# A change to a kernel

A Trainium2 kernel in raw Bass. Each change is traced through the code before it is run; then its result is given, and at the end why.

## The inputs

From the reference program:

~~~python
kernel_name = 'mk_flamingo_gated_d4_seqx_r8_42c45b'
~~~

The reference program's inputs, by name, type and shape:

~~~text
x: float32 [32, 128, 128]
ctx_1024: float32 [32, 128, 128]
mask_Bx1x1xS2_ik0: int32 [32, 1, 1, 128]
mask_1x1xSxS2_ff0: float32 [1, 1, 128, 128]
g_xattn: float32 [4]
g_ffn: float32 [4]
L0_xattn_Wq: float32 [128, 128]
L0_xattn_bq: float32 [128]
L0_xattn_Wk: float32 [128, 128]
L0_xattn_bk: float32 [128]
L0_xattn_Wv: float32 [128, 128]
L0_xattn_bv: float32 [128]
L0_xattn_Wo: float32 [128, 128]
L0_xattn_bo: float32 [128]
L0_ffn_router_w: float32 [8, 128]
L0_ffn_router_b: float32 [8]
L0_ffn_expert_weights: float32 [8, 128, 128]
L1_xattn_w_q: float32 [1024, 128]
L1_xattn_w_k: float32 [1024, 128]
L1_xattn_w_v: float32 [1024, 128]
L1_xattn_w_o: float32 [128, 1024]
L1_ffn_Wr: float32 [128, 8]
L1_ffn_W1: float32 [8, 128, 512]
L1_ffn_b1: float32 [8, 512]
L1_ffn_W2: float32 [8, 512, 128]
L1_ffn_b2: float32 [8, 128]
L2_xattn_Wq: float32 [128, 128]
L2_xattn_bq: float32 [128]
L2_xattn_Wk: float32 [128, 128]
L2_xattn_bk: float32 [128]
L2_xattn_Wv: float32 [128, 128]
L2_xattn_bv: float32 [128]
L2_xattn_Wo: float32 [128, 128]
L2_xattn_bo: float32 [128]
L2_ffn_rW1: float32 [128, 256]
L2_ffn_rb1: float32 [256]
L2_ffn_rW2: float32 [256, 4]
L2_ffn_rb2: float32 [4]
L2_ffn_We1: float32 [4, 128, 512]
L2_ffn_be1: float32 [4, 512]
L2_ffn_We2: float32 [4, 512, 128]
L2_ffn_be2: float32 [4, 128]
L3_xattn_Wq: float32 [128, 128]
L3_xattn_bq: float32 [128]
L3_xattn_Wk: float32 [128, 128]
L3_xattn_bk: float32 [128]
L3_xattn_Wv: float32 [8, 8]
L3_xattn_bv: float32 [8]
L3_xattn_Wo: float32 [128, 8]
L3_xattn_bo: float32 [128]
L3_ffn_w1: float32 [512, 128]
L3_ffn_conv_w: float32 [512, 1, 3]
L3_ffn_conv_b: float32 [512]
L3_ffn_w2: float32 [128, 512]
~~~

## The kernel

This version passes the check below. Parts that the changes do not touch are left out, as marked.

~~~python
import numpy as np
import concourse.bass as bass
from concourse import mybir
from contextlib import ExitStack
F32 = mybir.dt.float32
BF16 = mybir.dt.bfloat16
I32 = mybir.dt.int32
ALU = mybir.AluOpType
ACT = mybir.ActivationFunctionType
X_AXIS = mybir.AxisListType.X
NB, S, D = 32, 128, 128
NP = NB // 2
P = 128
# ... lines 14 to 20 left out
def wait(eng, sem, value):
    if isinstance(value, int) and value <= 0:
        return
    eng.wait_ge(sem, value)
def walk(eng, body):
    for b in (-2, -1, 0, 1):
        body(b, b % 2, b, b // 2)
    with eng.Fori(1, NB // 2 - 1) as i:
        for u in range(2):
            body(i * 2 + u, u, None, i)
    for b in (NB - 2, NB - 1):
        body(b, b % 2, b, b // 2)
def pairs(eng, body, n=NB):
    for b in (0, 1):
        body(b, b, 0)
    with eng.Fori(1, n // 2) as i:
        for u in range(2):
            body(i * 2 + u, u, i)
def ahead(eng, first, second, n=NB, lead=1):
# ... lines 40 to 52 left out
def inside(fixed, low, high=NB - 1):
    return fixed is None or low <= fixed <= high
class Chain:
    def __init__(self, eng, sem):
        self.eng, self.sem, self.count = eng, sem, 0
    def __call__(self, ins):
        self.count += 1
        ins.then_inc(self.sem, 1)
        self.eng.wait_ge(self.sem, self.count)
def cols(t, b, n):
    return t[:, bass.ds(b * n, n)]
class Loads:
    def __init__(self, nc, name):
        self.sem, self.total = nc.alloc_semaphore(f"loaded_{name}"), 0
# ... lines 67 to 70 left out
    st.small = {}
# ... lines 72 to 74 left out
        st.small[layer] = dict(w_q=tile("w_q", [P, D]), w_k=tile("w_k", [P, D]), w_v=tile("w_v", [P, D]),
                               w_o=tile("w_o", [P, D]),
                               b_q=tile("b_q", [P, 1]), b_k=tile("b_k", [P, 1]), b_v=tile("b_v", [P, D]),
                               b_o=tile("b_o", [P, D]))
    st.linear = dict(w_e=sb("w_e_f0", [P, 8, D]), w_r=sb("w_r_f0", [P, 8]), b_r=sb("b_r_f0", [P, 8]))
    st.wide = dict(w_q=sb("w_q_1", [P, H * DKW]), w_k=sb("w_k_1", [P, H * DKW]), w_v=sb("w_v_1", [P, H * DKW]),
                   w_o=sb("w_o_1", [P, H // 2, D]))
    st.capacity = dict(w_r=sb("w_r_f1", [P, 8]), b1=sb("b1_f1", [P, 8, 4]), b2=sb("b2_f1", [P, 8]))
    st.gelu = dict(r_w1=sb("r_w1_f2", [P, 2 * D]), r_w2=sb("r_w2_f2", [P, 2, 4]), r_b1=sb("r_b1_f2", [P, 2]),
                   r_b2=sb("r_b2_f2", [P, 4]), w1=sb("w1_f2", [P, 4, 512]), w2=sb("w2_f2", [P, 4, 4, D]),
                   b1=sb("b1_f2", [P, 16]), b2=sb("b2_f2", [P, 4 * D]))
    st.conv = dict(w1=sb("w1_f3", [P, 512]), w2=sb("w2_f3", [P, 512]), taps=sb("taps_f3", [P, 3, 512]),
                   conv_b=sb("conv_b_f3", [P, 512]),
                   w_tap=sb("w_tap_f3", [P, 3, 512]), w2_int=sb("w2_int_f3", [P, 4, D], BF16),
                   bias3=sb("bias3_f3", [P, 512], BF16), out_scale=sb("out_scale_f3", [P, 1]))
    st.loads = {n: Loads(nc, n) for n in ("attn0", "linear", "wide", "capacity", "attn2", "gelu", "attn3", "conv")}
# ... lines 91 to 142 left out
        def sem(n):
            return nc.alloc_semaphore(n)
        x_in, g_in, zeroed, consts = [sem(f"x_in{c}") for c in range(4)], sem("g_in"), sem("zeroed"), sem("consts")
        w_zero, swapped = sem("w_zero"), sem("swapped")
        block = ctx.enter_context(nc.Block())
        chunk = NB // 4
        @block.sync
        def _(sp):
            for c in range(4):
                sp.dma_start(st.x[:, c * chunk * D:(c + 1) * chunk * D].rearrange("p (b d) -> p b d", d=D),
                             arg["x"][c * chunk:(c + 1) * chunk].rearrange("b p d -> p b d")).then_inc(x_in[c], 16)
            sp.wait_ge(w_zero, 1)
            load_small(st, arg, sp, 0)
            load_linear(st, arg, sp)
# ... lines 157 to 195 left out
        def _(act):
            act.dma_start(st.gates[:, 0:4], arg["g_xattn"].partition_broadcast(P)).then_inc(g_in, 16)
            act.dma_start(st.gates[:, 4:8], arg["g_ffn"].partition_broadcast(P)).then_inc(g_in, 16)
            act.wait_ge(g_in, 32)
            nc.scalar.activation(st.tanh_g[:, :], st.gates[:, :], ACT.Tanh)
        @block.vector
        def _(dve):
            dve.wait_ge(consts, 1)
            nc.vector.tensor_copy(st.identb[:, :], st.ident[:, :])
            for c in range(4):
                dve.wait_ge(x_in[c], 16)
                for b in range(c * chunk, (c + 1) * chunk):
                    nc.vector.bn_stats(cols(st.stats, b, 6), cols(st.x, b, D))
            nc.vector.tensor_reduce(st.hmask4[:, :], st.hmask[:, :].rearrange("p (g j) -> p j g", j=4), axis=X_AXIS, op=ALU.add)
            nc.vector.tensor_reduce(st.ident32[:, :], st.ident[:, :].rearrange("p (g t) -> p t g", t=32), axis=X_AXIS, op=ALU.add)
def norm_scalars(nc, st, ctx, tag):
    chain, var_ready, std_ready, rstd_ready = (nc.alloc_semaphore(f"{n}_{tag}")
                                               for n in ("ln_chain", "ln_var", "ln_std", "ln_rstd"))
    s6 = st.stats[:, :].rearrange("p (b s) -> p b s", s=6)
    def on_vector(dve):
        link = Chain(dve, chain)
# ... lines 217 to 237 left out
def attention_small(nc, st, arg, layer, mask=None, select=False):
    GW = GB * S
    KV0, TQ0 = (4, NG) if select else (EARLY, 1)
    with ExitStack() as ctx:
        def sb(n, shape, dt=F32):
            return ctx.enter_context(nc.sbuf_tensor(f"{n}_{layer}", shape, dt))
        def ps(n, width, dt=F32):
            return ctx.enter_context(nc.psum_tensor(f"{n}_{layer}", [P, width], dt))
        def sem(n):
            return nc.alloc_semaphore(f"{n}_{layer}")
# ... lines 248 to 252 left out
        v_pad, spread, ones_pad, ones_b, own_rows = st.v_pad, st.spread, st.ones_pad, st.ones_b, st.own_rows
# ... lines 254 to 288 left out
        block = ctx.enter_context(nc.Block())
        gate = st.tanh_g[:, layer:layer + 1]
        scale = 1.0 / np.sqrt(float(DK))
        tiled = mask == "pairs"
        def real(b):
            return 0 <= b < NB
# ... lines 295 to 304 left out
        def _(sp):
            for c in range(NG):
                wait(sp, s["v_done"], c - 3)
                sp.dma_start(ctx_t[:, c % 4, :].rearrange("p (b k) -> p b k", b=GB),
                             arg["ctx_t"][c * GB:(c + 1) * GB].rearrange("b d k -> d b k")).then_inc(ctx_in[c % 4], 16)
# ... lines 310 to 345 left out
                p.tensor_copy(high, neg).then_inc(s["split"], 1)
                pool.wait_ge(s["split"], 3 * b + 1)
                p.tensor_tensor(left, neg, high, ALU.subtract).then_inc(s["split"], 1)
                pool.wait_ge(s["split"], 3 * b + 2)
                p.tensor_copy(mid, left).then_inc(s["split"], 1)
# ... lines 351 to 505 left out
            def project_out(b):
                if not real(b):
                    return
                pe.wait_ge(s["heads_ready"], b + 1)
                nc.tensor.matmul(heads[b % 2][:, 0:D], heads_t[:, b % 2, :], w_o[:, :], start=True, stop=True) \
                    .then_inc(s["y_done"], 1)
# ... lines 512 to 578 left out
            def exponents(b, pair):
                if not real(b):
                    return
                act.wait_ge(s["st_done"], 2 * b + pair + 1)
                wait(act, s["sums_done"], b - 1)
                bias = {"bias": key_cols[:, b:b + 1]} if mask == "keys" else {}
                nc.scalar.activation(probs[:, b % 2, pair, :], turned[:, :], ACT.Exp, **bias).then_inc(s["exp_done"], 1)
# ... lines 586 to 600 left out
        def _(dve):
# ... lines 602 to 604 left out
            def normalise(c):
                wait(dve, s["xt_done"], c - 1)
                for u in range(GB):
                    b = c * GB + u
                    last = v.tensor_scalar(xn[:, c % 2, u * D:(u + 1) * D], cols(st.x, b, D), cols(st.mean, b, 1),
                                           cols(st.rstd, b, 1), ALU.subtract, ALU.mult)
                last.then_inc(s["xn_done"], 1)
# ... lines 612 to 653 left out
            def add_result(b):
# ... lines 655 to 658 left out
                xb = cols(st.x, b, D)
# ... lines 660 to 678 left out
class Feed:
    def __init__(self, nc, st, ctx, tag, banks):
        self.nc, self.st, self.banks = nc, st, banks
        self.xn = ctx.enter_context(nc.sbuf_tensor(f"xn_{tag}", [P, 2, 2 * D], F32))
        self.xn_t = ctx.enter_context(nc.sbuf_tensor(f"xn_t_{tag}", [P, 2, 2 * S], F32))
        self.xn_done, self.xt_done, self.xnt_done = (
            nc.alloc_semaphore(f"{n}_{tag}") for n in ("xn_done", "xt_done", "xnt_done"))
# ... lines 686 to 688 left out
    def normalise(self, p, r):
        st = self.st
        for u in range(2):
            last = self.nc.vector.tensor_scalar(
                self.xn[:, r, u * D:(u + 1) * D], st.x[:, bass.ds(p * 2 * D + u * D, D)],
                st.mean[:, bass.ds(p * 2 + u, 1)], st.rstd[:, bass.ds(p * 2 + u, 1)], ALU.subtract, ALU.mult)
        return last
# ... lines 696 to 702 left out
    def scalar(self, act, p, r, base, out=None):
# ... lines 704 to 709 left out
        def sb(n, width):
            return ctx.enter_context(nc.sbuf_tensor(f"{n}_{tag}", [P, width], F32))
# ... lines 712 to 757 left out
def linear_experts(nc, st, arg):
    E, EPS = 8, 1e-10
    with ExitStack() as ctx:
        def sb(n, shape, dt=F32):
            return ctx.enter_context(nc.sbuf_tensor(f"{n}_f0", shape, dt))
        def ps(n):
            return ctx.enter_context(nc.psum_tensor(f"{n}_f0", [P, 512], F32))
        def sem(n):
            return nc.alloc_semaphore(f"{n}_f0")
# ... lines 767 to 769 left out
        bank = [ps(f"bank{i}") for i in range(8)]
        xt_ps, xt_ps2, logits = bank[0], bank[1], bank[2]
        direct = [[bank[4], bank[5]], [bank[0], bank[1]]]
        scaled = [[bank[6], bank[7]], [bank[2], bank[3]]]
        const, logit_done, direct_done, scaled_done, z_done, x_done, weights_done, chain = (
# ... lines 775 to 780 left out
        block = ctx.enter_context(nc.Block())
# ... lines 782 to 785 left out
        def _(sp):
            load_later_stages(st, arg, sp)
        @block.gpsimd
        def _(pool):
            router.pool(pool).then_inc(const, 1)
            def fold(p, r, half):
# ... lines 792 to 799 left out
                for u in range(2):
                    pool.wait_ge(folded[u], p * 2 + 2)
                    pool.wait_ge(summed[u], p * 4 + 4)
                    xb = st.x[:, bass.ds(p * 2 * D + u * D, D)]
# ... lines 804 to 835 left out
        def _(act):
# ... lines 837 to 840 left out
            def weigh(p, r, half):
                for u in range(2):
                    act.wait_ge(scaled_done, p * 2 + (u + 1))
                    wait(act, x_done, p * 2 + (u - 3))
                    for e in range(4):
                        last = nc.scalar.activation(z[:, r, u, e * D:(e + 1) * D], scaled[r][u][:, e * D:(e + 1) * D], ACT.Copy,
                                                    scale=weight_of(p, u, 4 + e))
# ... lines 848 to 850 left out
        def _(dve):
# ... lines 852 to 874 left out
            def add_experts(p, r, half):
                for e in range(4):
                    for u in range(2):
# ... lines 878 to 881 left out
                        xb = st.x[:, bass.ds(p * 2 * D + u * D, D)]
# ... lines 883 to 892 left out
def capacity_experts(nc, st, arg):
    E, HID, CAP = 8, 512, int(S / 8 * 1.25)
    WR = 4
    EC, HC, NS = E * CAP, HID // P, NB * CAP
    HALF = NS // 2
    with ExitStack() as ctx:
        def sb(n, shape, dt=F32):
            return ctx.enter_context(nc.sbuf_tensor(f"{n}_f1", shape, dt))
        def ps(n):
            return ctx.enter_context(nc.psum_tensor(f"{n}_f1", [P, 512], F32))
        def sem(n):
            return nc.alloc_semaphore(f"{n}_f1")
# ... lines 905 to 914 left out
        xt_ps, logits = ps("xt_ps"), ps("logits")
        bank = [ps(f"bank{i}") for i in range(6)]
# ... lines 917 to 924 left out
        block = ctx.enter_context(nc.Block())
        w1_d, w2_d = arg["L1_ffn_W1"], arg["L1_ffn_W2"]
        @block.sync
        def _(sp):
            for e in range(E):
                wait(sp, y_done, 2 * (e - WR + 1))
                sp.dma_start(w1[:, e % WR, :], w1_d[e]).then_inc(w_sem[e % WR], 16)
                sp.dma_start(w2[:, e % WR, :, :], w2_d[e].rearrange("(c p) d -> p c d", p=P)).then_inc(w_sem[e % WR], 16)
        @block.gpsimd
        def _(pool):
            for c in range(CAP):
                nc.gpsimd.memset(iota[:, c:c + 1], float(c))
            router.pool(pool).then_inc(const, 1)
            def pair_copy(p, r, half):
                wait(pool, row_done, p - 1)
                nc.gpsimd.tensor_copy(y_pair[:, r, :], y_slots[:, bass.ds(p * 2, 2), :, :].rearrange("p u e c -> p (u e c)")) \
                    .then_inc(yb_done, 1)
            pool.wait_ge(y_copied, 2 * E)
            pairs(pool, pair_copy, NP)
# ... lines 944 to 1009 left out
        def _(act):
# ... lines 1011 to 1024 left out
            for e in range(E):
                wait(act, y_done, 2 * (e - 1))
                for c in range(HC):
                    for h in range(2):
                        act.wait_ge(h_done, k + 1)
                        nc.scalar.activation(hidden[:, e % 2, c, h * HALF:(h + 1) * HALF], bank[k % 4][:, 0:HALF], ACT.Relu,
                                             bias=b1[:, e, c:c + 1]).then_inc(h_copied, 1)
                        k += 1
            def row_copy(p, r, half):
                act.wait_ge(row_done, p + 1)
                wait(act, out_done, p - 1)
                for u in range(2):
                    nc.scalar.activation(y_rows[:, r, u, :, :].rearrange("p a d -> p (a d)"), bank[2 * r + u][0:EC // 2, 0:2 * P],
                                         ACT.Copy)
                    nc.scalar.activation(scatter[:, r, u, :, :].rearrange("p a d -> p (a d)"),
                                         bank[2 * r + u][0:EC // 2, 2 * P:4 * P], ACT.Copy).then_inc(row_copied, 1)
            pairs(act, row_copy, NP)
        @block.vector
        def _(dve):
# ... lines 1044 to 1047 left out
            dve.wait_ge(const, 1)
            dve.wait_ge(st.loads["capacity"].sem, st.loads["capacity"].total)
            dve.wait_ge(logit_done, NP)
            router.vector(dve, link, logits, None)
            dve.sem_inc(count_done, 1)
# ... lines 1053 to 1064 left out
            def gather_feed(p, r, half):
                wait(dve, xs_done, p - 1)
                feed.normalise(p, r).then_inc(feed.xn_done, 1)
                selection(p, r).then_inc(sel_done, 1)
            dve.wait_ge(feed.xt_done, NP)
            pairs(dve, gather_feed, NP)
            for e in range(E):
                for h in range(2):
                    dve.wait_ge(y_done, 2 * e + h + 1)
                    v.tensor_scalar(y_slots[:, h * NB // 2:(h + 1) * NB // 2, e, :],
                                    bank[4 + h][:, 0:HALF].rearrange("p (b c) -> p b c", c=CAP), b2[:, e:e + 1], None,
                                    ALU.add).then_inc(y_copied, 1)
            def gated_selection(p, r):
# ... lines 1078 to 1080 left out
                v.tensor_tensor(select_g[:, r, :].rearrange("p (e c) -> p e c", c=CAP),
                                select[:, r, :].rearrange("p (e c) -> p e c", c=CAP),
                                cols(gate, p, 2 * E).unsqueeze(2).to_broadcast([P, 2 * E, CAP]), ALU.mult).then_inc(selg_done, 1)
            def residual(p, r):
                dve.wait_ge(out_done, p + 1)
                xp = cols(st.x, p, 2 * D)
                v.tensor_tensor(xp, bank[4 + r][:, 0:2 * D], xp, ALU.add).then_inc(x_scaled, 1)
                dve.wait_ge(x_scaled, p + 1)
                for u in range(2):
                    v.bn_stats(st.stats[:, bass.ds(p * 12 + u * 6, 6)], st.x[:, bass.ds(p * 2 * D + u * D, D)])
# ... lines 1091 to 1097 stand in the diff
        st.conv[n] for n in "w1 w2 taps conv_b w_tap w2_int bias3 out_scale".split())
    part = sb("part", [P, HID], BF16)
    w_sum, w_mean, w_inv = sb("w_sum", [P, 2]), sb("w_mean", [P, 2]), sb("w_inv", [P, 2])
    sums, tot_done = nc.alloc_semaphore("sums_cw"), nc.alloc_semaphore("tot_done_cw")
    def tensor(pe):
        pe.wait_ge(sums, 1)
        nc.tensor.matmul(tot[:, 0:2], st.ones[:, :], w_sum[:, :], start=True, stop=True).then_inc(tot_done, 1)
    def vector(dve, link):
        v = nc.vector
        dve.wait_ge(st.loads["conv"].sem, st.loads["conv"].total)
        link(v.tensor_reduce(w_sum[:, 0:1], w1[:, :], axis=X_AXIS, op=ALU.add, apply_absolute_value=True))
        link(v.tensor_reduce(w_sum[:, 1:2], w2[:, :], axis=X_AXIS, op=ALU.add, apply_absolute_value=True))
        dve.sem_inc(sums, 1)
        dve.wait_ge(tot_done, 1)
        link(v.tensor_scalar(w_mean[:, :], tot[:, 0:2], 1.0 / (HID * D), 1e-5, ALU.mult, ALU.max))
        link(v.reciprocal(w_inv[:, :], w_mean[:, :]))
        for k, w in enumerate((w1, w2)):
            link(v.tensor_scalar(w[:, :], w[:, :], w_inv[:, k:k + 1], MAGIC, ALU.mult, ALU.add))
            link(v.tensor_scalar(w[:, :], w[:, :], MAGIC - 1.0, MAGIC + 1.0, ALU.max, ALU.min))
# ... lines 1117 to 1123 stand in the diff
            if k == 0:
                link(v.tensor_scalar(bias3[:, :], part[:, :], row, None, ALU.mult))
            else:
                link(v.scalar_tensor_tensor(out=bias3[:, :], in0=part[:, :], scalar=row, in1=bias3[:, :],
                                            op0=ALU.mult, op1=ALU.add))
            link(v.tensor_tensor(conv_b[:, :], conv_b[:, :], part[:, :], ALU.subtract))
    return tensor, vector
def gelu_experts(nc, st, arg):
    E, HID, BLK = 4, 512, 4
    HC, NBLK, BT = HID // P, NB // 4, 4 * S
    with ExitStack() as ctx:
        def sb(n, shape, dt=F32):
            return ctx.enter_context(nc.sbuf_tensor(f"{n}_f2", shape, dt))
        def ps(n):
            return ctx.enter_context(nc.psum_tensor(f"{n}_f2", [P, 512], F32))
        def sem(n):
            return nc.alloc_semaphore(f"{n}_f2")
        r_w1, r_w2, r_b1, r_b2, w1, w2, b1, b2 = (st.gelu[n] for n in "r_w1 r_w2 r_b1 r_b2 w1 w2 b1 b2".split())
        loaded, n_loaded = st.loads["gelu"].sem, st.loads["gelu"].total
        xn_all = sb("xn_all", [P, NB * S])
# ... lines 1144 to 1146 left out
        xt_ps, logits = ps("xt_ps"), ps("logits")
        hb = [ps(f"hb{i}") for i in range(4)]
        yb = [ps("yb0"), ps("yb1")]
        (const, xn_copied, r_done, r_gelu, logit_done, h_done, h_gelu, y_done, y_biased, x_sem, chain) = (
            sem(n) for n in "const xn_copied r_done r_gelu logit_done h_done h_gelu y_done y_biased x_sem chain".split())
# ... lines 1152 to 1155 left out
        block = ctx.enter_context(nc.Block())
        @block.gpsimd
        def _(pool):
            router.pool(pool).then_inc(const, 1)
# ... lines 1160 to 1218 left out
        def _(act):
# ... lines 1220 to 1234 left out
            def gelu(k):
                for e in range(E):
                    m = k * E + e
                    wait(act, y_done, m - 1)
                    for c in range(HC):
                        act.wait_ge(h_done, m * HC + (c + 1))
# ... lines 1241 to 1246 left out
        def _(dve):
# ... lines 1248 to 1252 left out
            dve.wait_ge(const, 1)
# ... lines 1254 to 1258 left out
            def add_block(k):
                for e in range(E):
                    m = k * E + e
                    dve.wait_ge(y_done, m + 1)
                    wait(dve, x_sem, m * BLK - BLK)
                    v.tensor_tensor(y_sum[:, e % 2, :].rearrange("p (j d) -> p j d", d=D),
                                    yb[e % 2][:, :].rearrange("p (j d) -> p j d", d=D),
                                    b2[:, e * D:(e + 1) * D].unsqueeze(1).to_broadcast([P, BLK, D]), ALU.add).then_inc(y_biased, 1)
                    dve.wait_ge(y_biased, m + 1)
                    if not (isinstance(m, int) and m == 0):
                        dve.wait_ge(x_sem, m * BLK)
                    for j in range(BLK):
                        xb = st.x[:, bass.ds(k * BT + j * D, D)]
                        v.scalar_tensor_tensor(out=xb, in0=y_sum[:, e % 2, j * D:(j + 1) * D],
                                               scalar=weight[:, bass.ds(k * BLK * E + (j * E + e), 1)], in1=xb,
                                               op0=ALU.mult, op1=ALU.add).then_inc(x_sem, 1)
                dve.wait_ge(x_sem, k * E * BLK + E * BLK)
                for j in range(BLK):
                    v.bn_stats(st.stats[:, bass.ds(k * BLK * 6 + j * 6, 6)], st.x[:, bass.ds(k * BT + j * D, D)])
# ... lines 1278 to 1288 stand in the diff
        def sem(n):
            return nc.alloc_semaphore(f"{n}_f3")
# ... lines 1291 to 1437 stand in the diff
    with ExitStack() as ctx:
        def sb(n, shape, dt=F32):
            return ctx.enter_context(nc.sbuf_tensor(f"{n}_{layer}", shape, dt))
        def ps(n, width):
            return ctx.enter_context(nc.psum_tensor(f"{n}_{layer}", [P, width], F32))
        def sem(n):
            return nc.alloc_semaphore(f"{n}_{layer}")
# ... lines 1445 to 1453 left out
        heads, y_ps = ps("heads", CH * S), ps("y_ps", CH * S)
        names = ("xn_done made_done act_kept dve_kept s_done max_done exp_done inv_done prob_done t_done pt_done pv_done "
                 "heads_done acc_done x_done").split()
        s = {n: sem(n) for n in names}
        ctx_in = [sem("ctx_in0"), sem("ctx_in1")]
        ln_vector, ln_scalar = norm_scalars(nc, st, ctx, layer)
        block = ctx.enter_context(nc.Block())
        gate = st.tanh_g[:, layer:layer + 1]
        scale = 1.0 / float(np.sqrt(DKW))
        order = [("x", 0), ("k", 0), ("k", 1), ("k", 2), ("k", 3), ("q", 0), ("q", 1), ("q", 2), ("q", 3),
# ... lines 1464 to 1467 left out
        def kept_count(f):
            group, place = divmod(f, NF)
            own = kept_by[place]
# ... lines 1471 to 1476 left out
        def await_kept(eng, f):
            if f >= 0:
                own, count = kept_count(f)
                eng.wait_ge(s[own + "_kept"], count)
        def real(n):
            return 0 <= n < NO
# ... lines 1483 to 1485 left out
        def _(sp):
            for group in range(NGR):
                if group >= 2:
                    sp.wait_ge(s["made_done"], place_of(group - 2, "v", 3) + 1)
                sp.dma_start(ctx_t[:, group % 2, :].rearrange("p (b k) -> p b k", b=2),
                             arg["ctx_t"][2 * group:2 * group + 2].rearrange("b d k -> d b k")).then_inc(ctx_in[group % 2], 16)
        @block.gpsimd
        def _(pool):
            for n in range(NO):
                for h in range(2):
                    pool.wait_ge(s["inv_done"], 2 * n + h + 1)
                    p4 = probs[:, n % 2, h, :].rearrange("p (c k) -> p c k", k=S)
                    nc.gpsimd.tensor_tensor(p4, p4, inverse[:, n % 2, CH * h:CH * h + CH].unsqueeze(2).to_broadcast([P, CH, S]),
                                            ALU.mult).then_inc(s["prob_done"], 1)
        @block.tensor
        def _(pe):
            pe.wait_ge(st.loads["wide"].sem, st.loads["wide"].total)
            def make(f):
# ... lines 1504 to 1520 left out
                else:
                    w, moving = (w_k, ctx_t) if kind == "k" else (w_q, xn_t)
                    for c in range(2):
                        first = (2 * part + c) * PAIR
# ... lines 1525 to 1547 left out
            def contexts(n):
# ... lines 1549 to 1554 left out
                for c in range(CH):
                    for h in range(2):
                        first = (2 * c + h) * DKW
# ... lines 1558 to 1560 left out
            def project_out(n):
# ... lines 1562 to 1565 left out
                if o == 0:
                    wait(pe, s["x_done"], b)
                for c in range(CH):
                    last = nc.tensor.matmul(y_ps[:, 0:D], heads_t[:, n % 2, c * S:(c + 1) * S], w_o[:, CH * o + c, :],
                                            start=(o == 0 and c == 0), stop=(o == OCT - 1 and c == CH - 1))
                last.then_inc(s["acc_done"], 1)
            def turn(n):
                if not real(n):
                    return
                pe.wait_ge(s["prob_done"], 2 * n + 2)
                for h in range(2):
                    for c in range(CH):
                        for r in range(2):
                            at = r * 512 + (CH * h + c) * DKW
# ... lines 1580 to 1595 stand in the diff
            def keep(f):
                group, place = divmod(f, NF)
                kind, part = order[place]
                if kept_by[place] != "act":
                    return
                act.wait_ge(s["made_done"], f + 1)
                if kind == "x":
                    if group >= 2:
                        act.wait_ge(s["made_done"], place_of(group - 2, "q", 3) + 1)
                    last = nc.scalar.activation(xn_t[:, group % 2, :], made[f % 2][:, 0:2 * S], ACT.Copy)
                else:
                    wait(act, s["s_done"], 4 * (group - 1))
                    last = nc.scalar.activation(q_t[:, group % 2, 2 * part:2 * part + 2, :].rearrange("p c q -> p (c q)"),
                                                made[f % 2][:, :], ACT.Copy, scale=scale)
                last.then_inc(s["act_kept"], 1)
            def context_copy(n):
# ... lines 1612 to 1615 left out
                nc.scalar.activation(heads_t[:, n % 2, :], heads[:, :], ACT.Copy).then_inc(s["heads_done"], 1)
            def exponents(n, h):
                if not real(n):
# ... lines 1619 to 1621 left out
                for c in range(CH):
                    i = CH * h + c
                    last = nc.scalar.activation(probs[:, n % 2, h, c * S:(c + 1) * S],
                                                scores[n % 2][:, i * S:(i + 1) * S], ACT.Exp,
                                                bias=neg_max[:, n % 2, i:i + 1], accum_out=row_sum[:, n % 2, i:i + 1])
                last.then_inc(s["exp_done"], 1)
            for n in range(-4, NO + 1):
# ... lines 1629 to 1636 stand in the diff
        @block.vector
        def _(dve):
            v = nc.vector
            ln_vector(dve)
            def normalise(group):
                if group >= NGR:
                    return
                if group >= 2:
                    dve.wait_ge(s["made_done"], place_of(group - 2, "x", 0) + 1)
                for u in range(2):
                    b = 2 * group + u
                    last = v.tensor_scalar(xn[:, group % 2, u * D:(u + 1) * D], cols(st.x, b, D), cols(st.mean, b, 1),
                                           cols(st.rstd, b, 1), ALU.subtract, ALU.mult)
                last.then_inc(s["xn_done"], 1)
# ... lines 1651 to 1670 left out
            def maximum(n):
# ... lines 1672 to 1675 left out
                v.tensor_reduce(neg_max[:, n % 2, :], scores[n % 2][:, :].rearrange("p (h k) -> p h k", k=S),
                                axis=X_AXIS, op=ALU.max, negate=True).then_inc(s["max_done"], 1)
# ... lines 1678 to 1684 left out
            def add_result(b):
                dve.wait_ge(s["acc_done"], OCT * (b + 1))
                xb = cols(st.x, b, D)
# ... lines 1688 to 1693 left out
            for n in range(-4, NO + 2):
                todo = fills(n)
# ... lines 1696 to 1712 left out
def query_selection(nc, st, ctx, b_q, squares, norm_ps, turned_ps, rank_ps, dropped):
    def sb(n, shape):
        return ctx.enter_context(nc.sbuf_tensor(f"{n}_sel", shape, F32))
# ... lines 1716 to 1720 left out
    q2_done, norm_done, norm_read, turned_in, turned_out, tie_done, rank_done, chosen, masked, chain = (
        nc.alloc_semaphore(f"{n}_sel") for n in
# ... lines 1723 to 1725 left out
    def norms(pe, c):
# ... lines 1727 to 1729 left out
        for u in range(GB):
            b = c * GB + u
            first = (7 - b % 8) * H
# ... lines 1733 to 1766 left out
    def vector(dve):
        v = nc.vector
        link = Chain(dve, chain)
# ... lines 1770 to 1790 left out
        def ranks(half):
# ... lines 1792 to 1794 left out
            v.tensor_scalar(dropped[:, 2 * half:2 * half + 2, :], above[:, :, :], -BIG, BIG, ALU.mult, ALU.add).then_inc(chosen, 1)
# ... lines 1796 to 1816 left out
def program(nc, arg, out, stages=8):
    st = Persistent()
    with ExitStack() as ctx:
        def sb(n, shape, dt=F32):
            return ctx.enter_context(nc.sbuf_tensor(n, shape, dt))
        st.x = sb("x_state", [P, NB * D])
        st.stats = sb("ln_stats", [P, NB * 6])
        st.mean, st.rstd = sb("ln_mean", [P, NB]), sb("ln_rstd", [P, NB])
        st.ln_tmp, st.ln_var = sb("ln_tmp", [P, NB]), sb("ln_var", [P, NB])
        st.ident, st.identb = sb("ident", [P, P]), sb("identb", [P, P], BF16)
        st.ones, st.tri = sb("ones", [P, P]), sb("tri", [P, P])
        st.row0, st.causal, st.causal_swapped = (sb(n, [P, P], BF16) for n in ("row0", "causal", "causal_swapped"))
        st.hmask, st.hmask4, st.ident32 = sb("hmask", [P, H]), sb("hmask4", [P, 4]), sb("ident32", [P, 32])
        st.gates, st.tanh_g = sb("gates", [P, 8]), sb("tanh_g", [P, 8])
        st.v_pad, st.ones_pad = sb("v_pad", [P, 2, QUADS * (4 * 32 + DK)]), sb("ones_pad", [P, 32 + 3 * DK])
        st.spread, st.ones_b = sb("spread", [P, 2, 4 * (S + 1)], BF16), sb("ones_b", [P, P], BF16)
        st.own_rows = sb("own_rows", [P, 8, P], BF16)
# ... lines 1834 to 1836 left out
        todo = [
            lambda: attention_small(nc, st, arg, 0, mask="keys"),
            lambda: linear_experts(nc, st, arg),
            lambda: attention_wide(nc, st, arg),
            lambda: capacity_experts(nc, st, arg),
# ... lines 1842 to 1853 stand in the diff
    with ExitStack() as ctx:
        stored = ctx.enter_context(nc.semaphore("stored"))
        block = ctx.enter_context(nc.Block())
        chunk = NB // 4
        @block.sync
        def _(sp):
            for c in range(4):
                sp.dma_start(out[c * chunk:(c + 1) * chunk].rearrange("b p d -> p b d"),
                             st.x[:, c * chunk * D:(c + 1) * chunk * D].rearrange("p (b d) -> p b d", d=D)).then_inc(stored, 16)
            sp.wait_ge(stored, 64)
# ... lines 1864 to 1884 left out
    arrays, arg = {}, {}
# ... lines 1886 to 1888 left out
        arg[name] = nc.dram_tensor(f"in_{name}_dram", a.shape, _mybir.dt.from_np(a.dtype), kind="ExternalInput").ap()
# ... lines 1890 to 1893 left out
~~~

## The check

Each version is built for the chip and then run in the instruction-level simulator with its race detector on. The run must end, and the outputs must be finite and agree with the reference within bounds. A version can fail by a data race, a semaphore race, a deadlock, NaN or inf, wrong values, a read of memory that it has not written, or a refusal by the build. The simulator fills memory that was never written with NaN and refuses most reads of bytes that still belong to an earlier tile.

## Change 1, to the kernel above

~~~diff
--- before.py
+++ after.py
@@ -1091,7 +1091,7 @@
             ahead(dve, gated_selection, residual, NP, lead=2)
 MAGIC = 1.5 * 2.0 ** 23
 def conv_weights(nc, st, ctx, tot):
-    HID, TOP = 512, 127.0
+    HID = 512
     def sb(n, shape, dt=F32):
         return ctx.enter_context(nc.sbuf_tensor(f"{n}_cw", shape, dt))
     w1, w2, taps, conv_b, w_tap, w2_int, bias3, out_scale = (
@@ -1117,7 +1117,7 @@
         link(v.tensor_scalar(w1[:, :], w1[:, :], MAGIC, w_mean[:, 0:1], ALU.subtract, ALU.mult))
         link(v.tensor_scalar(w2_int[:, :, :].rearrange("p c d -> p (c d)"), w2[:, :], MAGIC, None, ALU.subtract))
         link(v.tensor_tensor(w_tap[:, :, :], taps[:, :, :], w1[:, :].unsqueeze(1).to_broadcast([P, 3, HID]), ALU.mult))
-        link(v.tensor_scalar(out_scale[:, :], w_mean[:, 1:2], st.tanh_g[:, 7:8], 1.0 / TOP, ALU.mult, ALU.mult))
+        link(v.tensor_scalar(out_scale[:, :], w_mean[:, 1:2], st.tanh_g[:, 7:8], None, ALU.mult))
         for k in range(3):
             row = st.ident[:, k:k + 1]
             link(v.tensor_copy(part[:, :], conv_b[:, :]))
@@ -1278,11 +1278,12 @@
             add_block(0)
             with dve.Fori(1, NBLK) as k:
                 add_block(k)
-def quantised_conv(nc, st, arg):
+def quantised_conv(nc, st, arg, out):
     HID = 512
     HC = HID // P
     TOP, LOW = 127.0, -128.0
-    GROUP = 8
+    groups = [(0, 2), (2, 4)] + [(b, b + 4) for b in range(4, NB, 4)]
+    stores = [(b, b + 4) for b in range(0, NB - 4, 4)] + [(NB - 4, NB - 2), (NB - 2, NB - 1), (NB - 1, NB)]
     with ExitStack() as ctx:
         def sb(n, shape, dt=F32):
             return ctx.enter_context(nc.sbuf_tensor(f"{n}_f3", shape, dt))
@@ -1291,147 +1292,180 @@
         def ps(n, dt=F32):
             return ctx.enter_context(nc.psum_tensor(f"{n}_f3", [P, 2048 // (2 if dt == BF16 else 4)], dt))
         w_tap, w2_int, bias3, out_scale = (st.conv[n] for n in ("w_tap", "w2_int", "bias3", "out_scale"))
-        ones_b = sb("ones_b", [P, P], BF16)
         xn_all = sb("xn_all", [P, NB * D])
         amax, scale, inv = sb("amax", [P, NB]), sb("scale", [P, NB]), sb("inv", [P, NB])
         xq = sb("xq", [P, 2, D])
         xq_t = sb("xq_t", [P, 2, S + 2])
         act_h = sb("act_h", [P, 2, HID])
-        hmax, hscale, hout = sb("hmax", [P, 2]), sb("hscale", [P, 2]), sb("hout", [P, 2])
+        hmax, hscale, hout = sb("hmax", [P, 2]), sb("hscale", [P, 2]), sb("hout", [P, 4])
         h_round, h_int = sb("h_round", [P, 2, HID]), sb("h_int", [P, 2, HID], BF16)
         h_int_t = sb("h_int_t", [P, 2, HID], BF16)
-        xt_ps = ps("xt_ps")
+        xt_ps = [ps("xt_ps0"), ps("xt_ps1")]
         conv = [ps("conv0"), ps("conv1")]
         ht_ps = [ps("ht_ps0", BF16), ps("ht_ps1", BF16)]
         y_ps = [ps("y_ps0"), ps("y_ps1")]
-        (const, xq_done, xt_done, xqt_done, conv_done, silu_done, hint_done, ht_done,
-         hintt_done, y_done, x_done, chain, loop_chain, row_chain, scaled, amax_done) = (
-            sem(n) for n in "const xq_done xt_done xqt_done conv_done silu_done hint_done "
-            "ht_done hintt_done y_done x_done chain loop_chain row_chain scaled amax_done".split())
+        (const, ln_ready, normed, amax_done, xq_done, xt_done, xqt_done, conv_done, silu_done, hround_done, hint_done, ht_done,
+         hintt_done, y_done, x_done, chain, row_chain, scaled, stored) = (
+            sem(n) for n in "const ln_ready normed amax_done xq_done xt_done xqt_done conv_done silu_done hround_done hint_done "
+            "ht_done hintt_done y_done x_done chain row_chain scaled stored".split())
         ln_vector, ln_scalar = norm_scalars(nc, st, ctx, "f3")
         block = ctx.enter_context(nc.Block())
+        def real(b):
+            return 0 <= b < NB
+        def normalise(eng, b):
+            return eng.tensor_scalar(cols(xn_all, b, D), cols(st.x, b, D), cols(st.mean, b, 1), cols(st.rstd, b, 1),
+                                     ALU.subtract, ALU.mult)
+        def quantise_rows(eng, link, first, end):
+            for b in range(first, end):
+                last = eng.tensor_scalar(cols(xn_all, b, D), cols(xn_all, b, D), cols(scale, b, 1), MAGIC, ALU.mult, ALU.add)
+            link(last)
+            own = xn_all[:, first * D:end * D]
+            link(eng.tensor_scalar(own, own, MAGIC + LOW, MAGIC + TOP, ALU.max, ALU.min))
+        def scale_back(eng, waiting, b):
+            wait(waiting, xt_done, b - 1)
+            eng.tensor_scalar(xq[:, b % 2, :], cols(xn_all, b, D), MAGIC, cols(inv, b, 1), ALU.subtract, ALU.mult) \
+                .then_inc(xq_done, 1)
+        @block.sync
+        def _(sp):
+            for first, end in stores:
+                sp.wait_ge(x_done, end)
+                sp.dma_start(out[first:end].rearrange("b p d -> p b d"),
+                             st.x[:, first * D:end * D].rearrange("p (b d) -> p b d", d=D)).then_inc(stored, 16)
+            sp.wait_ge(stored, 16 * len(stores))
         @block.gpsimd
         def _(pool):
-            nc.gpsimd.memset(xq_t[:, :, :], 0.0)
-            nc.gpsimd.memset(ones_b[:, :], 1.0).then_inc(const, 1)
-            p = nc.gpsimd
-            for c in range(NB // GROUP):
-                pool.wait_ge(amax_done, c + 1)
-                xg = xn_all[:, c * GROUP * D:(c + 1) * GROUP * D]
-                p.tensor_tensor(xg.rearrange("p (b d) -> p b d", d=D), xg.rearrange("p (b d) -> p b d", d=D),
-                                scale[:, c * GROUP:(c + 1) * GROUP].unsqueeze(2).to_broadcast([P, GROUP, D]), ALU.mult) \
-                    .then_inc(row_chain, 1)
-                pool.wait_ge(row_chain, 3 * c + 1)
-                p.tensor_scalar(xg, xg, MAGIC, MAGIC + LOW, ALU.add, ALU.max).then_inc(row_chain, 1)
-                pool.wait_ge(row_chain, 3 * c + 2)
-                p.tensor_scalar(xg, xg, MAGIC + TOP, MAGIC, ALU.min, ALU.subtract).then_inc(row_chain, 1)
-                pool.wait_ge(row_chain, 3 * c + 3)
-                def scale_back(b, r):
-                    wait(pool, xt_done, b - 1)
-                    p.tensor_tensor(xq[:, r, :], cols(xn_all, b, D), cols(inv, b, 1).to_broadcast([P, D]), ALU.mult) \
-                        .then_inc(xq_done, 1)
-                if c == 0:
-                    scale_back(0, 0)
-                    scale_back(1, 1)
-                with pool.Fori(c * GROUP // 2 + (c == 0), (c + 1) * GROUP // 2) as i:
-                    for u in range(2):
-                        scale_back(i * 2 + u, u)
+            nc.gpsimd.memset(xq_t[:, :, :], 0.0).then_inc(const, 1)
+            link = Chain(pool, row_chain)
+            pool.wait_ge(ln_ready, 1)
+            def rows_of(k):
+                first, end = groups[k]
+                for b in range(first, end):
+                    last = normalise(nc.gpsimd, b)
+                last.then_inc(normed, 1)
+            rows_of(1)
+            rows_of(2)
+            for k in range(1, len(groups)):
+                first, end = groups[k]
+                pool.wait_ge(amax_done, k)
+                quantise_rows(nc.gpsimd, link, first, end)
+                for b in range(first, end):
+                    scale_back(nc.gpsimd, pool, b)
+                if k + 2 < len(groups):
+                    rows_of(k + 2)
         @block.tensor
         def _(pe):
             pe.wait_ge(const, 1)
-            def body(b, r, fixed, half):
-                if inside(fixed, -2, NB - 3):
-                    pe.wait_ge(xq_done, b + 3)
-                    wait(pe, xqt_done, b + 2)
-                    nc.tensor.transpose(xt_ps[:, 0:S], xq[:, r, :], st.ident[:, :]).then_inc(xt_done, 1)
-                if inside(fixed, -1, NB - 2):
-                    pe.wait_ge(xqt_done, b + 2)
-                    wait(pe, silu_done, b)
-                    for k in range(3):
-                        nc.tensor.matmul(conv[1 - r][:, :], xq_t[:, 1 - r, k:k + S], w_tap[:, k, :], start=(k == 0), stop=False)
-                    nc.tensor.matmul(conv[1 - r][:, :], ones_b[:, :], bias3[:, :], start=False, stop=True) \
-                        .then_inc(conv_done, 1)
-                if inside(fixed, 1):
-                    project(b - 1, 1 - r)
-                if inside(fixed, 0):
-                    pe.wait_ge(hint_done, b + 1)
-                    wait(pe, hintt_done, b - 1)
-                    for c in range(HC):
-                        last = nc.tensor.transpose(ht_ps[r][:, c * S:(c + 1) * S], h_int[:, r, c * P:(c + 1) * P], st.identb[:, :])
-                    last.then_inc(ht_done, 1)
-            def project(b, r):
+            def turn_rows(b):
+                pe.wait_ge(xq_done, b + 1)
+                wait(pe, xqt_done, b - 1)
+                nc.tensor.transpose(xt_ps[b % 2][:, 0:S], xq[:, b % 2, :], st.ident[:, :]).then_inc(xt_done, 1)
+            def convolve(b):
+                pe.wait_ge(xqt_done, b + 1)
+                wait(pe, silu_done, b - 1)
+                for k in range(3):
+                    nc.tensor.matmul(conv[b % 2][:, :], xq_t[:, b % 2, k:k + S], w_tap[:, k, :], start=(k == 0), stop=False)
+                nc.tensor.matmul(conv[b % 2][:, :], st.ones_b[:, :], bias3[:, :], start=False, stop=True).then_inc(conv_done, 1)
+            def project(b):
                 pe.wait_ge(hintt_done, b + 1)
                 wait(pe, x_done, b - 1)
                 for c in range(HC):
-                    last = nc.tensor.matmul(y_ps[r][:, 0:D], h_int_t[:, r, c * S:(c + 1) * S], w2_int[:, c, :],
+                    last = nc.tensor.matmul(y_ps[b % 2][:, 0:D], h_int_t[:, b % 2, c * S:(c + 1) * S], w2_int[:, c, :],
                                             start=(c == 0), stop=(c == HC - 1))
                 last.then_inc(y_done, 1)
-            walk(pe, body)
-            project(NB - 1, (NB - 1) % 2)
+            def turn_hidden(b):
+                pe.wait_ge(hint_done, b + 1)
+                wait(pe, hintt_done, b - 1)
+                for c in range(HC):
+                    last = nc.tensor.transpose(ht_ps[b % 2][:, c * S:(c + 1) * S], h_int[:, b % 2, c * P:(c + 1) * P], st.identb[:, :])
+                last.then_inc(ht_done, 1)
+            for b in range(-3, NB + 1):
+                if real(b + 3):
+                    turn_rows(b + 3)
+                if real(b + 2):
+                    convolve(b + 2)
+                if real(b - 1):
+                    project(b - 1)
+                if real(b):
+                    turn_hidden(b)
         @block.scalar
         def _(act):
             ln_scalar(act)
             act.wait_ge(const, 1)
-            def body(b, r, fixed, half):
-                if inside(fixed, -2, NB - 3):
-                    act.wait_ge(xt_done, b + 3)
-                    wait(act, conv_done, b + 1)
-                    nc.scalar.activation(xq_t[:, r, 1:S + 1], xt_ps[:, 0:S], ACT.Copy).then_inc(xqt_done, 1)
-                if inside(fixed, -1, NB - 2):
-                    act.wait_ge(conv_done, b + 2)
-                    wait(act, hint_done, b)
-                    nc.scalar.activation(act_h[:, 1 - r, :], conv[1 - r][:, :], ACT.Silu).then_inc(silu_done, 1)
-                if inside(fixed, 0):
-                    act.wait_ge(ht_done, b + 1)
-                    wait(act, y_done, b - 1)
-                    nc.scalar.activation(h_int_t[:, r, :], ht_ps[r][:, 0:HID], ACT.Copy).then_inc(hintt_done, 1)
-            walk(act, body)
+            def copy_rows(b):
+                act.wait_ge(xt_done, b + 1)
+                wait(act, conv_done, b - 1)
+                nc.scalar.activation(xq_t[:, b % 2, 1:S + 1], xt_ps[b % 2][:, 0:S], ACT.Copy).then_inc(xqt_done, 1)
+            def silu(b):
+                act.wait_ge(conv_done, b + 1)
+                wait(act, hround_done, b - 1)
+                nc.scalar.activation(act_h[:, b % 2, :], conv[b % 2][:, :], ACT.Silu).then_inc(silu_done, 1)
+            def to_integers(b):
+                act.wait_ge(hround_done, b + 1)
+                wait(act, ht_done, b - 1)
+                nc.scalar.activation(h_int[:, b % 2, :], h_round[:, b % 2, :], ACT.Copy, bias=-MAGIC).then_inc(hint_done, 1)
+            def copy_hidden(b):
+                act.wait_ge(ht_done, b + 1)
+                wait(act, y_done, b - 1)
+                nc.scalar.activation(h_int_t[:, b % 2, :], ht_ps[b % 2][:, 0:HID], ACT.Copy).then_inc(hintt_done, 1)
+            for b in range(-3, NB):
+                if real(b + 3):
+                    copy_rows(b + 3)
+                if real(b + 2):
+                    silu(b + 2)
+                if real(b + 1):
+                    to_integers(b + 1)
+                if real(b):
+                    copy_hidden(b)
         @block.vector
         def _(dve):
             ln_vector(dve)
+            dve.sem_inc(ln_ready, 1)
             link = Chain(dve, chain)
             v = nc.vector
-            for c in range(NB // GROUP):
-                for b in range(GROUP * c, GROUP * (c + 1)):
-                    last = v.tensor_scalar(cols(xn_all, b, D), cols(st.x, b, D), cols(st.mean, b, 1), cols(st.rstd, b, 1),
-                                           ALU.subtract, ALU.mult)
-                link(last)
-                own = slice(c * GROUP, (c + 1) * GROUP)
-                link(v.tensor_reduce(amax[:, own], cols(xn_all, c, GROUP * D).rearrange("p (b d) -> p b d", d=D),
+            def scales(k):
+                own = slice(*groups[k])
+                link(v.tensor_reduce(amax[:, own], xn_all[:, own.start * D:own.stop * D].rearrange("p (b d) -> p b d", d=D),
                                      axis=X_AXIS, op=ALU.max, apply_absolute_value=True))
-                link(v.tensor_scalar(amax[:, own], amax[:, own], 1e-5, None, ALU.max))
-                v.tensor_scalar(inv[:, own], amax[:, own], 1.0 / TOP, None, ALU.mult)
-                link(v.reciprocal(scale[:, own], amax[:, own]))
-                link(v.tensor_scalar(scale[:, own], scale[:, own], TOP, None, ALU.mult))
-                dve.sem_inc(amax_done, 1)
-            def quantise(b, r):
-                base, n = b * 6, [0]
-                def step(ins):
-                    n[0] += 1
-                    ins.then_inc(loop_chain, 1)
-                    dve.wait_ge(loop_chain, base + n[0])
+                link(v.tensor_scalar(inv[:, own], amax[:, own], 1e-5, 1.0 / TOP, ALU.max, ALU.mult))
+                return v.reciprocal(scale[:, own], inv[:, own])
+            def scales_for_pool(k):
+                dve.wait_ge(normed, k)
+                scales(k).then_inc(amax_done, 1)
+            def quantise(b):
+                r = b % 2
                 dve.wait_ge(silu_done, b + 1)
-                step(v.tensor_reduce(hmax[:, r:r + 1], act_h[:, r, :], axis=X_AXIS, op=ALU.max, apply_absolute_value=True))
-                step(v.tensor_scalar(hmax[:, r:r + 1], hmax[:, r:r + 1], 1e-5, None, ALU.max))
-                step(v.reciprocal(hscale[:, r:r + 1], hmax[:, r:r + 1]))
-                step(v.tensor_scalar(hscale[:, r:r + 1], hscale[:, r:r + 1], TOP, None, ALU.mult))
-                step(v.tensor_scalar(h_round[:, r, :], act_h[:, r, :], hscale[:, r:r + 1], MAGIC, ALU.mult, ALU.add))
-                step(v.tensor_scalar(h_round[:, r, :], h_round[:, r, :], MAGIC + LOW, MAGIC + TOP, ALU.max, ALU.min))
-                wait(dve, ht_done, b - 1)
-                v.tensor_scalar(h_int[:, r, :], h_round[:, r, :], MAGIC, None, ALU.subtract).then_inc(hint_done, 1)
-                v.tensor_scalar(hout[:, r:r + 1], hmax[:, r:r + 1], out_scale[:, 0:1], None, ALU.mult).then_inc(scaled, 1)
-            def residual(b, r):
+                link(v.tensor_reduce(hmax[:, r:r + 1], act_h[:, r, :], axis=X_AXIS, op=ALU.max, apply_absolute_value=True))
+                link(v.tensor_scalar(hmax[:, r:r + 1], hmax[:, r:r + 1], 1e-5, 1.0 / TOP, ALU.max, ALU.mult))
+                link(v.reciprocal(hscale[:, r:r + 1], hmax[:, r:r + 1]))
+                wait(dve, hint_done, b - 1)
+                link(v.tensor_scalar(h_round[:, r, :], act_h[:, r, :], hscale[:, r:r + 1], MAGIC, ALU.mult, ALU.add))
+                v.tensor_scalar(h_round[:, r, :], h_round[:, r, :], MAGIC + LOW, MAGIC + TOP, ALU.max, ALU.min) \
+                    .then_inc(hround_done, 1)
+                wait(dve, x_done, b - 3)
+                v.tensor_scalar(hout[:, b % 4:b % 4 + 1], hmax[:, r:r + 1], out_scale[:, 0:1], None, ALU.mult).then_inc(scaled, 1)
+            def residual(b):
                 dve.wait_ge(y_done, b + 1)
                 dve.wait_ge(scaled, b + 1)
                 xb = cols(st.x, b, D)
-                v.scalar_tensor_tensor(out=xb, in0=y_ps[r][:, 0:D], scalar=hout[:, r:r + 1], in1=xb, op0=ALU.mult,
+                v.scalar_tensor_tensor(out=xb, in0=y_ps[b % 2][:, 0:D], scalar=hout[:, b % 4:b % 4 + 1], in1=xb, op0=ALU.mult,
                                        op1=ALU.add).then_inc(x_done, 1)
-            def batch(b, r, half):
-                quantise(b, r)
-                if not (isinstance(b, int) and b == 0):
-                    residual(b - 1, 1 - r)
-            pairs(dve, batch)
-            residual(NB - 1, 1)
+            for b in range(*groups[0]):
+                last = normalise(v, b)
+            link(last)
+            link(scales(0))
+            quantise_rows(v, link, *groups[0])
+            for b in range(*groups[0]):
+                scale_back(v, dve, b)
+            scales_for_pool(1)
+            scales_for_pool(2)
+            for b in range(-1, NB + 1):
+                if real(b + 1):
+                    quantise(b + 1)
+                if real(b - 1):
+                    residual(b - 1)
+                for k in range(3, len(groups)):
+                    if b == groups[k][0] - 7:
+                        scales_for_pool(k)
 def attention_wide(nc, st, arg):
     layer, PAIR, OCT = 1, 2 * DKW, 2
     NO, CH = NB * OCT, 4
@@ -1580,16 +1614,16 @@
                             last = nc.tensor.transpose(scores[n % 2][:, at:at + DKW], probs[rows(r), n % 2, h, c * S:(c + 1) * S],
                                                        st.ident[rows(r), rows(r)])
                 last.then_inc(s["t_done"], 2)
-            for n in range(-4, NO + 1):
+            for n in range(-4, NO + 2):
                 todo = fills(n)
                 for f in todo[:2]:
                     make(f)
+                project_out(n - 2)
                 score(n + 1)
                 turn(n)
                 contexts(n - 1)
                 for f in todo[2:]:
                     make(f)
-                project_out(n - 1)
         @block.scalar
         def _(act):
             ln_scalar(act)
@@ -1629,8 +1663,8 @@
                 todo = fills(n)
                 for f in todo[:2]:
                     keep(f)
+                exponents(n + 1, 0)
                 context_copy(n - 1)
-                exponents(n + 1, 0)
                 for f in todo[2:]:
                     keep(f)
                 exponents(n + 1, 1)
@@ -1842,12 +1876,14 @@
             lambda: attention_small(nc, st, arg, 2, mask="pairs", select=True),
             lambda: gelu_experts(nc, st, arg),
             lambda: attention_small(nc, st, arg, 3),
-            lambda: quantised_conv(nc, st, arg),
+            lambda: quantised_conv(nc, st, arg, out),
         ]
-        for stage in (range(stages) if isinstance(stages, int) else stages):
+        order = range(stages) if isinstance(stages, int) else stages
+        for stage in order:
             with nc.cleanup_on_exit():
                 todo[stage]()
-        store(nc, st, out)
+        if order[-1] != len(todo) - 1:
+            store(nc, st, out)
 class Persistent:
     pass
 def store(nc, st, out):
~~~

### Trace

1. Hunks in order.
- `conv_weights`: `TOP` goes; `out_scale` loses `1.0 / TOP`.
- `quantised_conv`: takes `out`; new lists `groups` and `stores`; local `ones_b` replaced by `st.ones_b`; `hout` grows to 4 columns; `xt_ps` becomes two banks; new semaphores `ln_ready`, `normed`, `hround_done`, `stored`; all loops unrolled; Pool normalises and quantises groups 1 to 8; ScalarE writes `h_int`; SP stores `st.x`.
- `attention_wide` TensorE: `project_out(n - 2)` moves ahead of `score`; the range ends at `NO + 2`.
- `attention_wide` ScalarE: `exponents(n + 1, 0)` moves ahead of `context_copy(n - 1)`.
- `program`: `store` is skipped when the last stage is 7.

2. Arithmetic. `hmax` now holds max/127, so `hscale` is 127/max and `hout = hmax * out_scale` carries 1/127 exactly once. `inv` is max(amax, 1e-5)/127 and `scale` its reciprocal. `xn*scale + MAGIC`, the clip, then `(x - MAGIC) * inv` match the old sequence. ScalarE Copy with `bias=-MAGIC` takes a difference of two nearby fp32 integers, exact, and -128..127 fit bf16. Whether the builder accepts a float bias on Copy is not printed, and the Trainium skill says only that bias may be an immediate.

3. Space and operands. PSUM: 2 + 2 + 2 + 2 = 8 banks of 8; `norm_scalars` shows no PSUM in its printed lines. Pool touches `xn_all`, `st.x`, `st.mean`, `st.rstd`, `scale`, `inv`, `xq`, `xq_t`, all SBUF. `st.ones_b` is [P, P] bf16 like `bias3`; `attention_small` unpacks it, but the line that fills it is left out.

4. Groups. `groups` is (0,2), (2,4), (4,8), ..., (28,32): nine entries. `normed` reaches k with `rows_of(k)`, and `scales_for_pool(k)` waits for k. `amax_done` reaches k with the reciprocal of group k; `inv` was linked before it. Is `normed` covered by its last instruction only? `last.then_inc(normed, 1)`: the Trainium skill page "GPSIMD Engine Reference" gives each core its own 16 partitions, and each core runs the instructions in turn, so the last completion covers the group. In `quantise_rows` both steps are linked before `scale_back` reads `xn_all`.

5. Can `xq_done` be met by the wrong engine's increment? VectorE increments it for b = 0, 1 and Pool from b = 2. Pool first waits `amax_done >= 1`, raised by the reciprocal in `scales(1)`, which VectorE issues after both `scale_back` calls, a `normed` wait and two linked instructions. Pool's `scale_back(2)` also waits `xt_done >= 1`, and b = 3 waits `xt_done >= 2`. The linked completions lie between VectorE's second increment and Pool's first, so the order 1, 2, 3 is fixed.

6. Deadlock through `scales_for_pool(k)`. Group 3 starts at 8 and is triggered at b = 1, after `quantise(2)` and `residual(0)`. `residual(0)` needs `project(0)`, TensorE trip 1, behind `turn_rows(4)` (group 2, already released) and `convolve(3)`. `normed >= 3` needs `rows_of(3)`, after `scale_back(3)` and `xt_done >= 2`: free. Group 4 is triggered at b = 5: `residual(4)` needs TensorE trip 5, which starts with `turn_rows(8)`, group 3, released at b = 1. `normed >= 4` follows `scale_back(7)`, `xt_done >= 6`, trip 2. Group 8 (start 28) fires at b = 21 and needs `turn_rows(24)`, group 7, released at b = 17. `rows_of(8)` follows `scale_back(23)`, `xt_done >= 22`. No cycle.

7. The main loop for cycles. TensorE trip b: `turn_rows(b+3)`, `convolve(b+2)`, `project(b-1)`, `turn_hidden(b)`. ScalarE trip b: `copy_rows(b+3)`, `silu(b+2)`, `to_integers(b+1)`, `copy_hidden(b)`. `convolve(b+2)` needs `copy_rows(b+2)` from ScalarE trip b-1. `copy_hidden(b)` needs TensorE trip b and `project(b-2)`. `to_integers(b+1)` needs `quantise(b+1)`, which needs `silu(b+1)` (trip b-1) and `hint_done >= b` (`to_integers(b-1)`, trip b-2); ahead of it on VectorE sits `residual(b-2)`, needing TensorE trip b-1. `silu(b+2)` needs `hround_done >= b+1`, `quantise(b)`. Every edge points to an earlier trip or an earlier place. At the end, TensorE trip 32 runs `project(31)` and VectorE trip 32 runs `residual(31)`, so `x_done` reaches 32.

8. Reuse of slots.
- `xq` slot: `wait(waiting, xt_done, b - 1)` covers `turn_rows(b-2)`.
- `xt_ps`: `wait(pe, xqt_done, b - 1)`. `xq_t`: `wait(act, conv_done, b - 1)`; the padding columns are covered by `const`.
- `conv`: `wait(pe, silu_done, b - 1)`. `act_h`: `hround_done >= b-1` fires after the linked readers of `quantise(b-2)`.
- `h_round`: `wait(dve, hint_done, b - 1)` covers ScalarE's read, which itself followed the clip. `h_int`: `wait(act, ht_done, b - 1)`.
- `ht_ps`, `h_int_t`, `y_ps`: `hintt_done`, `y_done`, `x_done` at b-1.
- `hout` slot b%4: `wait(dve, x_done, b - 3)` covers `residual(b-4)`, and `scaled >= b+1` guards the read.

9. `hmax` rewrite. The reduce of `quantise(b+2)` overwrites `hmax[:, r]`, which the `hout` instruction of b reads. With `residual(b-1)` now run after `quantise(b+1)`, is the read complete? Before `quantise(b+2)` VectorE has waited only `scaled >= b` (`residual(b-1)`, trip b), not b+1. But `quantise(b+1)` lies between them with four linked instructions whose completion VectorE waits for, and the Trainium skill page "PSUM — Partial Sum Buffer" calls the VectorE queue strict FIFO. The `link` waits close it.

10. `st.x`. Does `residual(b)` overwrite a row that Pool still reads? It waits `y_done >= b+1`, which descends from `scale_back(b)`, after `normalise(b)` and the linked steps. Each store waits `x_done >= end` and covers rows nobody writes again. `stores` has 7 + 3 = 10 entries covering 0 to 32, and the only wait is the full 160. `order[-1]` is 7, equal to `len(todo) - 1`, so `store` is skipped. `ln_ready` is a sequencer increment; it is sound if `ln_vector` ends in a link, and those lines are left out.

11. `attention_wide`. `project_out(n-2)` now reads `heads_t[:, n % 2]` at the start of trip n, ahead of `contexts(n-1)`; `context_copy(n)` overwrites that slot one trip later, after `contexts(n)`. `project_out(n-2)` needs `context_copy(n-2)`, ScalarE trip n-1, behind `exponents(n, 0)`, which needs `score(n)` from TensorE trip n-1: backward edges. It was the last call of trip n-1 and is now behind only two `make` calls of trip n. The last trip, NO+1, runs `project_out(NO-1)`. A cycle through those `make` calls would need one of them to wait on work queued behind a wait for `acc_done`, such as the one in VectorE's `add_result`. The VectorE loop order, `fills` and these waits are left out.

12. Weighing. No printed line shows a race, a miscount or a cycle. The riskiest new accesses are Pool's write of `xq[:, 0]` at b = 2, closed by `wait(waiting, xt_done, b - 1)`, and the `hmax` rewrite, closed by the links of `quantise(b+1)`. What stays open is the float bias on Copy, the contents of `st.ones_b`, the two-engine `xq_done` under the detector, whether `ln_vector` ends in a link ahead of `ln_ready`, and the unprinted waits of `attention_wide`. The forecast is a pass.

Verdict before the run: it passes the check (chance of passing: 66 in 100).

### Result

The version passed the check. It also gave the right result on a Trainium2 chip.

## Why change 1 passed

A near version failed with a data race:

~~~text
PsumBankConflict: PSUM bank conflict (core 0): Activation READ(xt_ps_f3) and the earlier PE WRITE(xt_ps_f3) both use PSUM bank 0, partitions 0-31, and nothing orders them: the earlier instruction is PE instruction #10380 and engine Activation is only synchronized with PE instructions through #10379.
Prior Instruction I-23659 :  PE Matmult wait:S[xq_done_f3]>=2 out=[dt.float32@xt_ps_f3_set+128:[[512, 128], [1, 128]]] in=[dt.float32@ident_set:[[128, 128], [1, 128]], dt.float32@xq_f3_set+128:[[256, 128], [1, 128]]] start_tensor_calc=True stop_tensor_calc=True is_transpose=True tile_size=(128, 128) tile_position=(0, 0)  update:S[xt_done_f3]++1
[cut]
~~~

From that version to this one (the hunks that bear on the fault; 4 others are left out):

~~~diff
--- before.py
+++ after.py
@@ -1298,8 +1298,8 @@
         xq_t = sb("xq_t", [P, 2, S + 2])
         act_h = sb("act_h", [P, 2, HID])
-        hmax, hscale, hout = sb("hmax", [P, 2]), sb("hscale", [P, 2]), sb("hout", [P, 2])
+        hmax, hscale, hout = sb("hmax", [P, 2]), sb("hscale", [P, 2]), sb("hout", [P, 4])
         h_round, h_int = sb("h_round", [P, 2, HID]), sb("h_int", [P, 2, HID], BF16)
         h_int_t = sb("h_int_t", [P, 2, HID], BF16)
-        xt_ps = ps("xt_ps")
+        xt_ps = [ps("xt_ps0"), ps("xt_ps1")]
         conv = [ps("conv0"), ps("conv1")]
         ht_ps = [ps("ht_ps0", BF16), ps("ht_ps1", BF16)]
@@ -1359,5 +1359,5 @@
                 pe.wait_ge(xq_done, b + 1)
                 wait(pe, xqt_done, b - 1)
-                nc.tensor.transpose(xt_ps[:, b % 2 * S:(b % 2 + 1) * S], xq[:, b % 2, :], st.ident[:, :]).then_inc(xt_done, 1)
+                nc.tensor.transpose(xt_ps[b % 2][:, 0:S], xq[:, b % 2, :], st.ident[:, :]).then_inc(xt_done, 1)
             def convolve(b):
                 pe.wait_ge(xqt_done, b + 1)
@@ -1395,5 +1395,5 @@
                 act.wait_ge(xt_done, b + 1)
                 wait(act, conv_done, b - 1)
-                nc.scalar.activation(xq_t[:, b % 2, 1:S + 1], xt_ps[:, b % 2 * S:(b % 2 + 1) * S], ACT.Copy).then_inc(xqt_done, 1)
+                nc.scalar.activation(xq_t[:, b % 2, 1:S + 1], xt_ps[b % 2][:, 0:S], ACT.Copy).then_inc(xqt_done, 1)
             def silu(b):
                 act.wait_ge(conv_done, b + 1)
~~~

The weakest place is `xt_ps`. `turn_rows(b)` waits `wait(pe, xqt_done, b - 1)`, which covers `copy_rows(b - 2)` and leaves `copy_rows(b - 1)` free to overlap the transpose of row b.

The rule is from the Trainium skill page "PSUM — Partial Sum Buffer": two engines on one bank and quadrant at once collide even on disjoint columns. The wait is therefore enough only because `xt_ps = [ps("xt_ps0"), ps("xt_ps1")]` gives two tiles of 512 fp32, a bank each, and `xt_ps[b % 2][:, 0:S]` sends neighbouring rows to different banks.

The near version kept one tile and split it by column, `xt_ps[:, b % 2 * S:(b % 2 + 1) * S]`. The message names transpose I-23659, with `wait:S[xq_done_f3]>=2` and output `xt_ps_f3_set+128`: that is `turn_rows(1)`, whose `xqt_done` wait has value 0 and is dropped. The ScalarE read is `copy_rows(0)`: it waits for `xt_done` 1 and so is synchronised through #10379, not #10380, while every later `copy_rows` waits for this transpose or a later one. Message and page agree. The near version on a chip: not run.

The kernel before the change also had one `xt_ps`; there `wait(pe, xqt_done, b + 2)`, ahead of the transpose of row b + 2, covered the copy of the row just before.

The trace in hindsight. Steps 4 to 10 decided it, and their counts hold: nine groups, ten stores, a wait of 160, four links.

Step 8 closed `xt_ps` on `wait(pe, xqt_done, b - 1)` alone and did not say that this wait needs the two banks noted in steps 1 and 3. Step 12 left `xt_ps` out of its riskiest accesses.

Steps 3 (`st.ones_b`), 10 (`ln_ready`) and 11 (`attention_wide` waits) met left-out lines and said so. The pass settles those for the check, along with the float bias on Copy and the two-engine `xq_done`. The chip result comes from its own run.

To carry over. When a change relaxes the wait on a PSUM buffer from the previous user to the one two back, check that the two slots are separate banks. Column halves of one bank still collide when TensorE writes one while ScalarE reads the other.
